# Attention softmax moved off the Pool engine: exponent bias and row sums on ScalarE, normalisation on VectorE

A Trainium2 kernel in raw Bass, reviewed for correctness before it was run.

## The reference

~~~python
import numpy as np
import jax
import jax.numpy as jnp
def _softmax(x, axis=-1):
    return jax.nn.softmax(x, axis=axis)
def _gelu(x):
    return jax.nn.gelu(x, approximate=True)
def _silu(x):
    return jax.nn.silu(x)
def _sigmoid(x):
    return jax.nn.sigmoid(x)
def _layernorm(x, axis=-1, eps=1e-05):
    m = jnp.mean(x, axis=axis, keepdims=True)
    v = jnp.var(x, axis=axis, keepdims=True)
    return (x - m) / jnp.sqrt(v + eps)
def _scatter_add(tgt, idx, src, axis=0):
    return tgt.at[idx].add(src)
def _segment_sum(src, seg, n):
    return jax.ops.segment_sum(src, seg, n)
kernel_name = 'mk_vit_tower_d1_tok_img768_r4_1b4a77'
def setup_inputs(seed: int=0):
    np.random.seed(seed)
    _w = jnp.asarray
    def _rec_inputs():
        import jax
        import jax.numpy as jnp
        _rk = jax.random.key(seed)
        x = -4.65018e-05 + 0.999886 * jax.random.normal(jax.random.fold_in(_rk, 1), (32, 3, 96, 96), jnp.float32)
        return x
    x = _rec_inputs()
    def _L0_tok_setup():
        import jax, jax.numpy as jnp
        import numpy as np
        PATCH = 16
        key = jax.random.key(seed)
        ks = jax.random.split(key, 5)
        bs, C, H, W = (64, 3, 128, 128)
        R, E, P2 = (5, 192, PATCH * PATCH)
        x = jax.random.normal(ks[0], (bs, C, H, W), dtype=jnp.float32)
        W_repr = jax.random.normal(ks[1], (R, C), dtype=jnp.float32) * (1.0 / np.sqrt(C))
        b_repr = jax.random.normal(ks[2], (R,), dtype=jnp.float32) * 0.02
        W_proj = jax.random.normal(ks[3], (R, E, P2), dtype=jnp.float32) * (1.0 / np.sqrt(P2))
        b_proj = jax.random.normal(ks[4], (R, E), dtype=jnp.float32) * 0.02
        return {'x': x, 'W_repr': W_repr, 'b_repr': b_repr, 'W_proj': W_proj, 'b_proj': b_proj}
    _L0_tok_all = _L0_tok_setup()
    _L0_tok_in = {k: v for k, v in _L0_tok_all.items() if k in ('W_repr', 'b_repr', 'W_proj', 'b_proj')}
    del _L0_tok_all
    def _L0_attn_setup():
        import jax, jax.numpy as jnp
        import numpy as np
        DIM = 192
        NUM_HEADS = 12
        DIM_HEAD = 64
        SCALE = 1.0 / DIM_HEAD ** 0.5
        key = jax.random.key(seed)
        k1, k2, k3 = jax.random.split(key, 3)
        x = jax.random.normal(k1, (8, 256, DIM), dtype=jnp.float32)
        W_qkv = jax.random.normal(k2, (3 * NUM_HEADS * DIM_HEAD, DIM), dtype=jnp.float32) * 0.02
        W_out = jax.random.normal(k3, (DIM, NUM_HEADS * DIM_HEAD), dtype=jnp.float32) * 0.02
        return {'x': x, 'W_qkv': W_qkv, 'W_out': W_out}
    _L0_attn_all = _L0_attn_setup()
    _L0_attn_in = {k: v for k, v in _L0_attn_all.items() if k in ('W_qkv', 'W_out')}
    del _L0_attn_all
    def _L0_ffn_setup():
        import jax, jax.numpy as jnp
        import numpy as np
        B, S, D, E = (8, 256, 192, 8)
        F = 4 * D
        key = jax.random.key(seed)
        ks = jax.random.split(key, 5)
        scale = 0.02
        x = jax.random.normal(ks[0], (B, S, D), jnp.float32)
        gate_w = jax.random.normal(ks[1], (D, E), jnp.float32) * scale
        gate_b = jnp.zeros((E,), jnp.float32)
        w1 = jax.random.normal(ks[2], (E, D, F), jnp.float32) * scale
        b1 = jnp.zeros((E, F), jnp.float32)
        w2 = jax.random.normal(ks[3], (E, F, D), jnp.float32) * scale
        b2 = jnp.zeros((E, D), jnp.float32)
        return {'x': x, 'gate_w': gate_w, 'gate_b': gate_b, 'w1': w1, 'b1': b1, 'w2': w2, 'b2': b2}
    _L0_ffn_all = _L0_ffn_setup()
    _L0_ffn_in = {k: v for k, v in _L0_ffn_all.items() if k in ('gate_w', 'gate_b', 'w1', 'b1', 'w2', 'b2')}
    del _L0_ffn_all
    return {'x': x, 'L0_tok_W_repr': _L0_tok_in['W_repr'], 'L0_tok_b_repr': _L0_tok_in['b_repr'], 'L0_tok_W_proj': _L0_tok_in['W_proj'], 'L0_tok_b_proj': _L0_tok_in['b_proj'], 'L0_attn_W_qkv': _L0_attn_in['W_qkv'], 'L0_attn_W_out': _L0_attn_in['W_out'], 'L0_ffn_gate_w': _L0_ffn_in['gate_w'], 'L0_ffn_gate_b': _L0_ffn_in['gate_b'], 'L0_ffn_w1': _L0_ffn_in['w1'], 'L0_ffn_b1': _L0_ffn_in['b1'], 'L0_ffn_w2': _L0_ffn_in['w2'], 'L0_ffn_b2': _L0_ffn_in['b2']}
def reference(x, L0_tok_W_repr, L0_tok_b_repr, L0_tok_W_proj, L0_tok_b_proj, L0_attn_W_qkv, L0_attn_W_out, L0_ffn_gate_w, L0_ffn_gate_b, L0_ffn_w1, L0_ffn_b1, L0_ffn_w2, L0_ffn_b2):
    import jax
    import jax.numpy as jnp
    def _L0_tok_ref(x, W_repr, b_repr, W_proj, b_proj):
        import jax, jax.numpy as jnp
        import numpy as np
        PATCH = 16
        bs, C, H, W = x.shape
        R = W_repr.shape[0]
        ph = pw = PATCH
        h, w = (H // ph, W // pw)
        y = jnp.einsum('bchw,rc->bhwr', x, W_repr) + b_repr
        y = y.reshape(bs, h, ph, w, pw, R)
        y = y.transpose(5, 0, 1, 3, 2, 4).reshape(R, bs, h * w, ph * pw)
        out = jnp.einsum('rbnp,rep->bne', y, W_proj) + b_proj.sum(axis=0)
        return out
    def _L0_attn_ref(x, W_qkv, W_out):
        import jax, jax.numpy as jnp
        import numpy as np
        DIM = 192
        NUM_HEADS = 12
        DIM_HEAD = 64
        SCALE = 1.0 / DIM_HEAD ** 0.5
        B, T, _ = x.shape
        qkv = x @ W_qkv.T
        qkv = qkv.reshape(B, T, 3, NUM_HEADS, DIM_HEAD)
        q, k, v = (qkv[:, :, i].transpose(0, 2, 1, 3) for i in range(3))
        logits = jnp.einsum('bhtd,bhsd->bhts', q, k) / SCALE
        att = jax.nn.softmax(logits, axis=-1)
        o = jnp.einsum('bhts,bhsd->bhtd', att, v)
        cat = o.transpose(0, 2, 1, 3).reshape(B, T, NUM_HEADS * DIM_HEAD)
        return cat @ W_out.T
    def _L0_ffn_ref(x, gate_w, gate_b, w1, b1, w2, b2):
        import jax, jax.numpy as jnp
        import numpy as np
        B, S, D, E = (8, 256, 192, 8)
        F = 4 * D
        orig_shape = x.shape
        xt = x.reshape(-1, x.shape[-1])
        gates = jax.nn.softmax(xt @ gate_w + gate_b, axis=-1)
        expert_idx = jnp.argmax(gates, axis=-1)
        out = jnp.zeros_like(xt)
        n_experts = w1.shape[0]
        for e in range(n_experts):
            h = jax.nn.gelu(xt @ w1[e] + b1[e], approximate=False)
            y = h @ w2[e] + b2[e]
            out = jnp.where((expert_idx == e)[:, None], y, out)
        return out.reshape(orig_shape)
    h = _L0_tok_ref(x, L0_tok_W_repr, L0_tok_b_repr, L0_tok_W_proj, L0_tok_b_proj)
    h = h + _L0_attn_ref(_layernorm(h, axis=-1), L0_attn_W_qkv, L0_attn_W_out)
    h = h + _L0_ffn_ref(_layernorm(h, axis=-1), L0_ffn_gate_w, L0_ffn_gate_b, L0_ffn_w1, L0_ffn_b1, L0_ffn_w2, L0_ffn_b2)
    return h
_drawn_inputs = setup_inputs
def setup_inputs(seed=0):
    import zlib
    import numpy as np
    out = dict(_drawn_inputs(seed))
    spreads = {'L0_ffn_gate_b': (0.0, 0.1), 'L0_ffn_b1': (0.0, 0.726), 'L0_ffn_b2': (0.0, 0.1)}
    factors = {'L0_tok_b_repr': 2.759, 'L0_tok_b_proj': 3.134}
    for name, (base, spread) in spreads.items():
        noise = np.random.default_rng([zlib.crc32(name.encode()), seed]).standard_normal(out[name].shape)
        drawn = base * np.exp(spread * noise) if base else spread * noise
        out[name] = jnp.asarray(drawn.astype(out[name].dtype))
    for name, factor in factors.items():
        out[name] = (out[name] * factor).astype(out[name].dtype)
    return out
~~~

## The kernel before

This version passed the check below.

Parts that the change does not touch are left out, as marked.

~~~python
from contextlib import ExitStack
import numpy as np
import concourse.bass as bass
from concourse import mybir
ALU = mybir.AluOpType
ACT = mybir.ActivationFunctionType
AX = mybir.AxisListType
F32 = mybir.dt.float32
F32R = mybir.dt.float32r
BF16 = mybir.dt.bfloat16
U32 = mybir.dt.uint32
I32 = mybir.dt.int32
IMAGES, CHANNELS, SIDE, PATCH = 32, 3, 96, 16
GRID = SIDE // PATCH
PER_IMAGE = GRID * GRID
TOKENS = IMAGES * PER_IMAGE
REPR, D = 5, 192
HEADS, DH = 12, 64
HD = HEADS * DH
EXPERTS, FF = 8, 768
P = 128
NB = 4
BT = TOKENS // NB
TT = 96
NT = BT // TT
KX = CHANNELS * PATCH * PATCH // P
DA, DB = 128, 64
PAIRS = HEADS // 2
GROUPS = [(0, 108), (108, 108), (216, 72)]
GMAX = 108
HQ = 4
UNITS = [(q, g) for q in range(HEADS // HQ) for g in range(len(GROUPS))]
NU = len(UNITS)
LAG_T, LAG_AV = 2, 3
EPS = 1e-5
LOGIT_SCALE = 8.0
MASKED = -1.0e30
SLOT = 128
FFT = (TOKENS + EXPERTS * (SLOT - 1)) // SLOT
FCH = FF // P
SPARE_ROW = TOKENS
LISTS = EXPERTS * TOKENS
SPARE_SLOTS = 3 * P
PERM_COLS = (LISTS + SPARE_SLOTS) // P
ACC = [0, 1, 2, 3]
SC_BANK, TR_BANK, AV_BANK = 4, 5, 6
# ... lines 47 to 64 left out
OPENING = ([("bias",)] + [("tok", t) for t in range(NT)] + [("xt", t) for t in range(NT)]
           + [("q", 0), ("k", 0), ("q", 1), ("k", 1)] + [("v", g, f) for g in range(3) for f in range(2)])
MIDDLE, FINAL = per_block_products(False), per_block_products(True)
# ... lines 68 to 76 left out
def build(nc, xT, w_proj, w_repr, b_repr, b_proj, w_qkv, w_out, gate_w, gate_b, w1, b1, w2, b2, out):
    table = nc.dram_tensor("token_table", [TOKENS + 1, 2 * D], F32, kind="Internal").ap()
    perm = nc.dram_tensor("expert_lists", [LISTS + SPARE_SLOTS, 1], U32, kind="Internal").ap()
    with ExitStack() as ctx:
        def sb(name, shape, dt=F32):
            return ctx.enter_context(nc.sbuf_tensor(name, shape, dt))
        def sem(name):
            return ctx.enter_context(nc.semaphore(name))
        psum = ctx.enter_context(nc.psum_tensor("psum", [P, 8, 512], F32))
# ... lines 86 to 89 left out
        wb = sb("wb", [P, 2, D])
        bias = sb("bias", [TT, D])
        wqA_hi = sb("wqA_hi", [DA, 3 * HD], F32R)
        wqA_lo = sb("wqA_lo", [DA, 3 * HD], F32R)
# ... lines 94 to 124 left out
        wp = v[:, :, :].rearrange("p g c -> p (g c)")[:, 0:2 * REPR * D].rearrange("p (h r e) -> p h r e", h=2, r=REPR)
        probs = sb("probs", [GMAX, 3, HQ * GMAX])
        probsT = sb("probsT", [GMAX, 3, HQ * GMAX])
        oT = sb("oT", [P, PAIRS, BT])
        top = sb("top", [GMAX, 3, HQ])
        total = sb("total", [GMAX, 3, HQ])
        share = sb("share", [GMAX, 3, HQ])
        rows = sb("rows", [TT, NT, 2 * D])
        xn = rows[:, :, D:2 * D]
# ... lines 134 to 163 left out
        zeros = sb("zeros", [1, 2 * D])
        spare = sb("spare", [P, PERM_COLS], U32)
        xbf = xb[:, :, :].rearrange("p k n -> p (k n)")
        xg = [xbf[:, i * 2 * D:(i + 1) * 2 * D] for i in range(4)]
        fxA = [xn2A[:, 0:SLOT], xn2A[:, SLOT:2 * SLOT]]
        fxB = [xn2B[:, 0:SLOT], xn2B[:, SLOT:2 * SLOT]]
        qTf = qT[:, :, :].rearrange("p k n -> p (k n)")
        kTf = kT[:, :, :].rearrange("p k n -> p (k n)")
        oTf = oT[:, :, :].rearrange("p k n -> p (k n)")
        hid = [qTf[:, 0:FF], qTf[:, FF:2 * FF]]
        hidT = [kTf[:, 0:FF], kTf[:, FF:2 * FF]]
        b2s = kTf[:, 2 * FF:2 * FF + EXPERTS * D].rearrange("p (e d) -> p e d", e=EXPERTS)
        res = [oTf[:, i * D:(i + 1) * D] for i in range(4)]
        yo = [oTf[:, (4 + i) * D:(5 + i) * D] for i in range(4)]
        x_here = sem("x_here")
        wp_here = sem("wp_here")
        wq_here = sem("wq_here")
        wq_hi_ready = sem("wq_hi_ready")
        wq_split = sem("wq_split")
        wo_here = sem("wo_here")
        w12_here = sem("w12_here")
        b2_here = sem("b2_here")
        inits_out = sem("inits_out")
        full = [sem(f"acc_full{i}") for i in ACC]
        free = [sem(f"acc_free{i}") for i in ACC]
        sc_full, sc_free = sem("sc_full"), sem("sc_free")
        tr_full, tr_free = sem("tr_full"), sem("tr_free")
        av_full, av_free = sem("av_full"), sem("av_free")
        top_ready = sem("top_ready")
        shifted = sem("shifted")
        exp_ready = sem("exp_ready")
        share_ready = sem("share_ready")
        probs_ready = sem("probs_ready")
        ln_stats = sem("ln_stats")
        ln_rstd = sem("ln_rstd")
        xn_ready = sem("xn_ready")
        rows_ready = sem("rows_ready")
        hres_ready = sem("hres_ready")
        onehot_ready = sem("onehot_ready")
        place_ready = sem("place_ready")
        rows_sent = sem("rows_sent")
        lists_sent = sem("lists_sent")
        dve_step = sem("dve_step")
        pool_step = sem("pool_step")
        waited = {"dve": sem("dve_waited"), "pool": sem("pool_waited")}
        consts_ready = sem("consts_ready")
        weff_ready = sem("weff_ready")
        tiles_ready = sem("tiles_ready")
        ids_here = [sem(f"ids_here{j}") for j in range(FFT)]
        xg_here = [sem(f"xg_here{i}") for i in range(4)]
        fxt_full, fx_ready = sem("fxt_full"), sem("fx_ready")
        up_full, hid_ready = sem("up_full"), sem("hid_ready")
        hidt_full, hidt_ready = sem("hidt_full"), sem("hidt_ready")
        down_full, y_ready = sem("down_full"), sem("y_ready")
        res_ready = sem("res_ready")
        yo_free = sem("yo_free")
        out_sent = [sem(f"out_sent{i}") for i in range(4)]
        def acc(bank):
            return psum[:, ACC[bank], :]
        def taken(eng, slot):
            bank, before_it = slot
            eng.wait_ge(free[bank], before_it + 1)
        def all_taken(eng, keys, b, opening=False, following=None):
            last = {}
            for key in keys:
                last[product(key, b, opening)[0]] = product(key, b, opening)
            for bank, slot in last.items():
                if following is None or bank != following[0]:
                    taken(eng, slot)
        def complete(eng, slot):
            bank, before_it = slot
            eng.wait_ge(full[bank], before_it + 1)
        def passed(name, eng):
            eng.sem_inc(waited[name], 1)
        def unit(u):
            q, g = UNITS[u]
            return (q, g) + GROUPS[g]
        block = ctx.enter_context(nc.Block())
        @block.sync
        def _(sp):
# ... lines 244 to 266 left out
            with sp.Fori(0, NB - 1) as b:
                body(b, False)
            sp.wait_ge(sc_full, NU * NB)
            sp.dma_start(b2s, b2.partition_broadcast(P)).then_inc(b2_here, 16)
            body(NB - 1, True)
# ... lines 272 to 278 left out
        def _(pe):
# ... lines 280 to 306 left out
            def values(g, f, slot):
                dst = into(slot)
                t0, n = GROUPS[g]
                col = 2 * HD + f * (HD // 2)
                ts, cs = slice(t0, t0 + n), slice(col, col + HD // 2)
                split_product(dst[0:n, 0:HD // 2], [
                    (xnA_hi[:, ts], wqA_hi[:, cs]), (xnA_lo[:, ts], wqA_hi[:, cs]), (xnA_hi[:, ts], wqA_lo[:, cs]),
                    (xnB[:, ts], wqB_hi[:, cs]), (xnB_hi[:, ts], wqB_lo[:, cs])]).then_inc(full[slot[0]], 1)
            def scores(u, b):
                q, g, t0, n = unit(u)
                pe.wait_ge(sc_free, NU * b + u + 1)
                for i in range(2):
                    c = 2 * q + i
                    mm = pe.matmul(psum[0:n, SC_BANK, 2 * i * n:2 * (i + 1) * n], qT[:, c, t0:t0 + n],
                                   kT[:, c, 2 * t0:2 * (t0 + n)], start=True, stop=True)
                mm.then_inc(sc_full, 1)
            def turn_probs(u, b):
                q, g, t0, n = unit(u)
                pe.wait_ge(probs_ready, NU * b + u + 1)
                pe.wait_ge(tr_free, NU * b + u + 1)
                for i in range(HQ):
                    mm = pe.transpose(psum[0:n, TR_BANK, i * n:(i + 1) * n], probs[0:n, u % 3, i * n:(i + 1) * n],
                                      ident[0:n, 0:n])
                mm.then_inc(tr_full, 1)
            def attend(u, b):
                q, g, t0, n = unit(u)
                pe.wait_ge(tr_free, NU * b + u + 2)
                pe.wait_ge(av_free, NU * b + u + 1)
                for i in range(2):
                    c = 2 * q + i
# ... lines 337 to 339 left out
            def project(t, slot, b):
                dst = into(slot)
                pe.wait_ge(av_free, NU * b + NU + 1)
                for c in range(PAIRS):
                    mm = pe.matmul(dst[0:TT, 0:D], oT[:, c, t * TT:(t + 1) * TT], wo[:, c, :],
# ... lines 345 to 372 left out
            pe.wait_ge(weff_ready, 1)
            slot = product(("bias",), 0, opening=True)
            dst = into(slot)
            pe.matmul(dst[0:TT, 0:D], ones[:, :], wb[:, 0, :], start=True, stop=False)
# ... lines 377 to 396 left out
            def body(b, last):
                for s in range(NU + LAG_AV):
                    if s < NU:
                        if s in (3, 6):
                            all_taken(pe, [(w, c) for c in (2 * (s // 3), 2 * (s // 3) + 1) for w in "qk"], b)
# ... lines 402 to 405 left out
                    elif s < 9 and not last:
                        if s == 6:
                            pe.wait_ge(x_here, 16 * b + 32)
                        tokens(s - 6, product(("tok", s - 6), b))
                    if LAG_T <= s < NU + LAG_T:
                        turn_probs(s - LAG_T, b)
                    if s >= LAG_AV:
# ... lines 413 to 495 left out
        def _(act):
            act.sem_inc(tr_free, 1)
            act.sem_inc(av_free, 1)
            act.wait_ge(wq_here, 48)
            act.copy(wqA_hi[:, :], rawA).then_inc(wq_hi_ready, 1)
            act.copy(wqB_hi[:, :], rawB).then_inc(wq_hi_ready, 1)
            act.wait_ge(wq_split, 2)
            act.dma_start(w1A[:, :, :], w1[0:DA, :, :]).then_inc(w12_here, 16)
            act.dma_start(w1B[0:DB, :, :], w1[DA:D, :, :]).then_inc(w12_here, 16)
            act.dma_start(w1B[DB:DB + 1, :, :], b1).then_inc(w12_here, 16)
            act.dma_start(w2s[:, :, :, :], w2).then_inc(w12_here, 16)
            def take_q(c, slot):
                complete(act, slot)
                act.copy(qT[:, c, :], acc(slot[0])[:, 0:BT]).then_inc(free[slot[0]], 1)
            def take_k(c, slot):
                complete(act, slot)
                src = acc(slot[0])
                for i in range(2):
                    rows_ = slice(DH * i, DH * (i + 1))
                    for t0, n, m in ((0, GMAX, 2), (2 * GMAX, BT - 2 * GMAX, 1)):
                        dst = kT[rows_, c, 2 * t0:2 * t0 + 2 * m * n].rearrange("p (g i n) -> p g i n", i=2, n=n)
                        cp = act.copy(dst[:, :, i, :], src[rows_, t0:t0 + m * n].rearrange("p (g n) -> p g n", n=n))
                cp.then_inc(free[slot[0]], 1)
            def take(w, c, slot):
                (take_q if w == "q" else take_k)(c, slot)
            act.wait_ge(consts_ready, 1)
            for c in range(2):
                for w in "qk":
                    take(w, c, product((w, c), 0, opening=True))
            def body(b, last):
                for s in range(NU + LAG_AV):
                    if s < 6:
                        for w, c in step_products(s):
                            take(w, c, product((w, c), b))
                    if LAG_T <= s < NU + LAG_T:
                        u = s - LAG_T
                        q, g, t0, n = unit(u)
                        act.wait_ge(tr_full, NU * b + u + 1)
                        act.copy(probsT[0:n, u % 3, 0:HQ * n], psum[0:n, TR_BANK, 0:HQ * n]).then_inc(tr_free, 1)
                    if s >= LAG_AV:
                        u = s - LAG_AV
                        q, g, t0, n = unit(u)
                        act.wait_ge(av_full, NU * b + u + 1)
                        src = psum[:, AV_BANK, 0:HQ * n].rearrange("p (c i n) -> p c i n", c=2, i=2)
                        for i in range(2):
                            rows_ = slice(DH * i, DH * (i + 1))
                            cp = act.copy(oT[rows_, 2 * q:2 * q + 2, t0:t0 + n], src[rows_, :, i, :])
                        cp.then_inc(av_free, 1)
                    if s < NU:
                        q, g, t0, n = unit(s)
                        act.wait_ge(shifted, NU * b + s + 1)
                        act.activation(probs[0:n, s % 3, 0:HQ * n], probs[0:n, s % 3, 0:HQ * n], ACT.Exp,
                                       scale=LOGIT_SCALE).then_inc(exp_ready, 1)
                    if s >= 10 and not last:
                        take("qk"[s - 10], 0, product(("qk"[s - 10], 0), b))
                if not last:
                    take("q", 1, product(("q", 1), b))
                    take("k", 1, product(("k", 1), b))
                for t in range(NT):
                    slot = product(("gt", t), b)
                    complete(act, slot)
                    act.copy(xn2A[:, t * TT:(t + 1) * TT], acc(slot[0])[:, 0:TT])
                    act.copy(xn2B[0:DB, t * TT:(t + 1) * TT],
                             acc(slot[0])[0:DB, TT:2 * TT]).then_inc(free[slot[0]], 1)
            with act.Fori(0, NB - 1) as b:
                body(b, False)
            body(NB - 1, True)
            def gelu(r, i):
                j = r * 4 + i
                act.wait_ge(up_full, j + 1)
                p2 = i % 2
                act.activation(hid[p2][:, 0:512], psum[:, 2 * p2, :], ACT.Gelu)
                act.activation(hid[p2][:, 512:FF], psum[:, 2 * p2 + 1, 0:FF - 512], ACT.Gelu).then_inc(hid_ready, 1)
            with act.Fori(0, FFT // 4) as r:
                for i in range(4):
                    gelu(r, i)
        @block.vector
        def _(dve):
            steps = [0, 0]
            def own(ins):
                ins.then_inc(dve_step, 1)
                steps[0] += 1
# ... lines 578 to 582 left out
            def layernorm(dst, src, kind, t, n_before):
                dve.wait_ge(ln_rstd, n_before + 1)
                return dve.tensor_scalar(dst, src, mv[:, kind, t, 0:1], rstd[:, kind, t:t + 1],
                                         ALU.subtract, ALU.mult)
            def take_tokens(t, slot, n_before):
                complete(dve, slot)
                dve.tensor_tensor(h[:, t, :], acc(slot[0])[0:TT, 0:D], bias[:, :], ALU.add).then_inc(free[slot[0]], 1)
                taken(dve, slot)
                layernorm_stats(h[:, t, :], 0, t, n_before)
            def take_xnT(t, slot):
# ... lines 593 to 595 left out
                own(dve.tensor_copy(xnB_hi[:, ts], src[0:DB, TT:2 * TT]))
                dve.tensor_tensor(xnA_lo[:, ts], src[:, 0:TT], xnA_hi[:, ts], ALU.subtract)
                dve.tensor_tensor(xnB[DB:2 * DB, ts], src[0:DB, TT:2 * TT], xnB_hi[:, ts],
                                  ALU.subtract).then_inc(free[slot[0]], 1)
            def take_v(g, f, slot):
                t0, n = GROUPS[g]
                complete(dve, slot)
                dve.tensor_copy(v[0:n, g, f * (HD // 2):(f + 1) * (HD // 2)],
# ... lines 604 to 610 left out
            for r in range(REPR):
                if r == 0:
                    ins = dve.tensor_scalar(wb[:, :, :], wp[:, :, r, :], br[:, r:r + 1], None, ALU.mult)
                else:
                    ins = dve.scalar_tensor_tensor(wb[:, :, :], wp[:, :, r, :], br[:, r:r + 1], wb[:, :, :],
                                                   ALU.mult, ALU.add)
                own(ins)
            dve.engine_nop().then_inc(weff_ready, 1)
            for r in range(REPR):
                for c in range(CHANNELS):
                    s = r * CHANNELS + c
                    if r == 0:
                        ins = dve.tensor_scalar(weff[:, c, :, :], wp[:, :, r, :], wr[:, s:s + 1], None, ALU.mult)
                    else:
                        ins = dve.scalar_tensor_tensor(weff[:, c, :, :], wp[:, :, r, :], wr[:, s:s + 1],
                                                       weff[:, c, :, :], ALU.mult, ALU.add)
                own(ins)
            dve.engine_nop().then_inc(weff_ready, 1)
            slot = product(("bias",), 0, opening=True)
            complete(dve, slot)
            dve.tensor_copy(bias[:, :], acc(slot[0])[0:TT, 0:D]).then_inc(free[slot[0]], 1)
            taken(dve, slot)
            for t in range(NT):
                take_tokens(t, product(("tok", t), 0, opening=True), t)
            dve.wait_ge(consts_ready, 1)
            own(dve.tensor_copy(iota[:, :], iota_i[:, :]))
            dve.tensor_scalar(filled[:, :], iota[:, 0:EXPERTS], float(TOKENS), None, ALU.mult)
            own(dve.tensor_copy(tok_f[:, :], tok_i[:, :]))
            for t in range(NT):
                layernorm(xn[:, t, :], h[:, t, :], 0, t, t).then_inc(xn_ready, 1)
            dve.wait_ge(wq_hi_ready, 1)
            dve.tensor_tensor(wqA_lo[:, :], rawA, wqA_hi[:, :], ALU.subtract).then_inc(wq_split, 1)
            dve.wait_ge(wq_hi_ready, 2)
            dve.tensor_tensor(wqB_lo[:, :], rawB[0:DB, :], wqB_hi[0:DB, :], ALU.subtract).then_inc(wq_split, 1)
            for t in range(NT):
                take_xnT(t, product(("xt", t), 0, opening=True))
            for g in range(3):
                for f in range(2):
                    take_v(g, f, product(("v", g, f), 0, opening=True))
            before_blocks = steps[0]
            def body(b, last):
                steps[0] = 0
                steps[1] = before_blocks + b * OWN_PER_BLOCK
                lns = NT + b * 2 * NT
                def finish_sum(u):
                    q, g, t0, n = unit(u)
                    dve.wait_ge(exp_ready, NU * b + u + 1)
                    own(dve.tensor_reduce(total[0:n, u % 3, :], probs[0:n, u % 3, 0:HQ * n]
                                          .rearrange("p (h n) -> p h n", n=n), AX.X, ALU.add))
                    dve.reciprocal(share[0:n, u % 3, :], total[0:n, u % 3, :]).then_inc(share_ready, 1)
                for s in range(NU + 1):
                    if s < NU:
                        q, g, t0, n = unit(s)
                        dve.wait_ge(sc_full, NU * b + s + 1)
                        sc = probs[0:n, s % 3, 0:HQ * n].rearrange("p (h n) -> p h n", n=n)
                        dve.tensor_tensor(sc, psum[0:n, SC_BANK, 0:HQ * n].rearrange("p (h n) -> p h n", n=n),
                                          mask[0:n, 0:n].unsqueeze(1).to_broadcast([n, HQ, n]),
                                          ALU.add).then_inc(sc_free, 1)
                        dve.wait_ge(sc_free, NU * b + s + 2)
                        dve.tensor_reduce(top[0:n, s % 3, :], sc, AX.X, ALU.max).then_inc(top_ready, 1)
                    if s >= 1:
                        finish_sum(s - 1)
                    if not last:
                        if 7 <= s:
                            t = s - 7
                            if t == 0:
                                dve.wait_ge(rows_sent, 16 * b + 16)
                            layernorm(xn[:, t, :], h[:, t, :], 0, t, lns + t).then_inc(xn_ready, 1)
                        if 6 <= s < 9:
                            if s == 6:
                                dve.wait_ge(hres_ready, b + 1)
                            take_tokens(s - 6, product(("tok", s - 6), b), lns + s - 6)
                        if s == 9:
                            for t in range(NT):
                                take_xnT(t, product(("xt", t), b))
                if last:
                    lns -= NT
                if last:
                    dve.wait_ge(rows_sent, 16 * b + 16)
                for t in range(NT + 1):
                    if t < NT:
                        slot = product(("o", t), b)
                        complete(dve, slot)
                        dve.tensor_tensor(rows[:, t, 0:D], acc(slot[0])[0:TT, 0:D], hres[:, t, :],
                                          ALU.add).then_inc(free[slot[0]], 1)
                        taken(dve, slot)
                        layernorm_stats(rows[:, t, 0:D], 1, t, lns + NT + t)
                    if t >= 1:
                        layernorm(rows[:, t - 1, D:2 * D], rows[:, t - 1, 0:D], 1, t - 1,
                                  lns + NT + t - 1).then_inc(rows_ready, 1)
                if not last:
# ... lines 702 to 709 left out
                for t in range(NT):
                    ins = dve.max(lgmax[:, t, :], lg[:, t, :])
                own(ins)
                passed("dve", dve)
# ... lines 714 to 716 left out
                own(dve.tensor_copy(chosen[:, :], lgidx[:, :, 0]))
                dve.tensor_tensor(onehot[:, :, :], iota[:, 0:EXPERTS].unsqueeze(1).to_broadcast([TT, NT, EXPERTS]),
                                  chosen[:, :].unsqueeze(2).to_broadcast([TT, NT, EXPERTS]),
                                  ALU.is_equal).then_inc(onehot_ready, 1)
                if not last:
# ... lines 722 to 726 left out
                own(dve.tensor_tensor(place[:, :, :], rk[0:TT, 0:NT * EXPERTS].rearrange("p (t e) -> p t e", t=NT),
                                      filled[:, :].unsqueeze(1).to_broadcast([TT, NT, EXPERTS]), ALU.add))
                dve.tensor_tensor(filled[:, :], rk[0:TT, NT * EXPERTS:(NT + 1) * EXPERTS], filled[:, :],
                                  ALU.add).then_inc(free[slot[0]], 1)
                own(dve.tensor_tensor(place[:, :, :], place[:, :, :], onehot[:, :, :], ALU.mult))
                own(dve.tensor_reduce(place_f[:, :], place[:, :, :], AX.X, ALU.add))
                dve.wait_ge(lists_sent, 16 * NT * (b + 1))
                dve.tensor_copy(tok_id[:, :], tok_f[:, :])
                dve.tensor_copy(place_i[:, :], place_f[:, :]).then_inc(place_ready, 1)
                own(dve.tensor_scalar(tok_f[:, :], tok_f[:, :], float(BT), None, ALU.add))
                if not last:
                    assert steps[0] == OWN_PER_BLOCK, steps[0]
            with dve.Fori(0, NB - 1) as b:
                body(b, False)
            body(NB - 1, True)
            e8 = iota[0:1, 0:EXPERTS]
            j16 = iota[0:1, 0:FFT].unsqueeze(2).to_broadcast([1, FFT, EXPERTS])
            def over_tiles(row):
                return row.unsqueeze(1).to_broadcast([1, FFT, EXPERTS])
            own(dve.scalar_tensor_tensor(cnt[:, :], e8, -float(TOKENS), filled[0:1, :], ALU.mult, ALU.add))
            own(dve.tensor_scalar(tr[:, 0:9], iota[0:1, 0:9], float(SLOT), None, ALU.mult))
            own(dve.tensor_tensor(steps9[:, :, :], cnt[:, :].unsqueeze(2).to_broadcast([1, EXPERTS, 9]),
                                  tr[:, 0:9].unsqueeze(1).to_broadcast([1, EXPERTS, 9]), ALU.is_gt))
            own(dve.tensor_reduce(ntile[:, :], steps9[:, :, :], AX.X, ALU.add))
            own(dve.tensor_tensor_scan(tend[:, :], ones[0:1, 0:EXPERTS], ntile[:, :], 0.0, ALU.mult, ALU.add))
            own(dve.tensor_tensor(off[:, :], tend[:, :], ntile[:, :], ALU.subtract))
            own(dve.tensor_scalar(off[:, :], off[:, :], -float(SLOT), None, ALU.mult))
            own(dve.scalar_tensor_tensor(off[:, :], e8, float(TOKENS), off[:, :], ALU.mult, ALU.add))
            own(dve.tensor_tensor(grid[:, :, :], over_tiles(tend[:, :]), j16, ALU.is_le))
            own(dve.tensor_reduce(te[:, :], grid[:, :, :], AX.X, ALU.add))
            own(dve.tensor_tensor(grid[:, :, :], over_tiles(e8), te[:, :].unsqueeze(2).to_broadcast([1, FFT, EXPERTS]),
                                  ALU.is_equal))
            own(dve.scalar_tensor_tensor(grid2[:, :, :], j16, float(SLOT), over_tiles(off[:, :]), ALU.mult, ALU.add))
            own(dve.tensor_tensor(grid2[:, :, :], grid2[:, :, :], grid[:, :, :], ALU.mult))
            own(dve.tensor_reduce(tr[:, :], grid2[:, :, :], AX.X, ALU.add))
            own(dve.tensor_scalar(tr2[:, :], te[:, :], float(EXPERTS), float(LISTS), ALU.is_ge, ALU.mult))
            own(dve.tensor_tensor(tr[:, :], tr[:, :], tr2[:, :], ALU.add))
            own(dve.tensor_scalar(te7[:, :], te[:, :], float(EXPERTS - 1), None, ALU.min))
            dve.tensor_copy(tile_row[:, :], tr[:, :])
            dve.memset(fxB[0][DB:DB + 1, :], 1.0)
# ... lines 767 to 769 left out
            def take_x(r, i):
# ... lines 771 to 775 left out
                dve.tensor_tensor(res[i % 4], xg[i % 4][:, 0:D], b2s[:, bass.ds(e, 1), :].rearrange("p o d -> p (o d)"),
                                  ALU.add).then_inc(res_ready, 1)
            def take_hidden(r, i):
                j = r * 4 + i
# ... lines 780 to 782 left out
            def finish(r, i):
# ... lines 784 to 786 left out
                dve.wait_ge(yo_free, j + 1)
                dve.tensor_tensor(yo[i % 4], psum[:, 6, 0:D], res[i % 4], ALU.add).then_inc(y_ready, 1)
            dve.wait_ge(b2_here, 16)
            take_x(0, 0)
# ... lines 791 to 801 left out
        def _(pool):
# ... lines 803 to 824 left out
                               pattern=[[1, TT]], channel_multiplier=-1)
            images = GMAX // PER_IMAGE
            m3 = mask[:, :].rearrange("p (j n) -> p j n", n=PER_IMAGE)
            own(pool.affine_select(out=m3, in_=m3, compare_op=ALU.is_ge, fill=MASKED, base=0,
                                   pattern=[[-PER_IMAGE, images], [0, PER_IMAGE]], channel_multiplier=1))
            pool.affine_select(out=m3, in_=m3, compare_op=ALU.is_ge, fill=MASKED, base=PER_IMAGE - 1,
                               pattern=[[PER_IMAGE, images], [0, PER_IMAGE]],
                               channel_multiplier=-1).then_inc(consts_ready, 1)
            def inverse_std(kind, t, n_before, n_own):
                pool.wait_ge(ln_stats, n_before + 1)
                passed("pool", pool)
                pool.tensor_scalar(veps[:, kind, t:t + 1], mv[:, kind, t, 1:2], EPS, None,
                                   ALU.add).then_inc(pool_step, 1)
                pool.wait_ge(pool_step, n_own)
                pool.tensor_tensor(rstd[:, kind, t:t + 1], veps[:, kind, t:t + 1], minus_half[:, :],
                                   ALU.pow).then_inc(ln_rstd, 1)
            consts = pools[0]
            for t in range(NT):
                inverse_std(0, t, t, consts + t + 1)
            def send_places(n):
                pool.wait_ge(place_ready, n + 1)
                passed("pool", pool)
                for t in range(NT):
                    pool.indirect_dma_start(out=perm, out_offset=bass.IndirectOffsetOnAxis(ap=place_i[:, t:t + 1], axis=0),
                                            in_=tok_id[:, t:t + 1], in_offset=None).then_inc(lists_sent, 16)
            pool.wait_ge(inits_out, 32)
            def body(b, last):
                lns = NT + b * 2 * NT
                for s in range(NU + 1):
                    if s < NU:
                        q, g, t0, n = unit(s)
                        sc = probs[0:n, s % 3, 0:HQ * n].rearrange("p (h n) -> p h n", n=n)
                        pool.wait_ge(top_ready, NU * b + s + 1)
                        pool.tensor_tensor(sc, sc, top[0:n, s % 3, :].unsqueeze(2).to_broadcast([n, HQ, n]),
                                           ALU.subtract).then_inc(shifted, 1)
                    if s >= 1:
                        q, g, t0, n = unit(s - 1)
                        sc = probs[0:n, (s - 1) % 3, 0:HQ * n].rearrange("p (h n) -> p h n", n=n)
                        pool.wait_ge(share_ready, NU * b + s)
                        pool.tensor_tensor(sc, sc, share[0:n, (s - 1) % 3, :].unsqueeze(2).to_broadcast([n, HQ, n]),
                                           ALU.mult).then_inc(probs_ready, 1)
                    if s == 2:
                        pool.wait_ge(xn_ready, NT * b + NT)
                        pool.wait_ge(rows_ready, NT * b + 1)
                        passed("pool", pool)
                        pool.tensor_copy(hres[:, :, :], h[:, :, :]).then_inc(hres_ready, 1)
                    if s == 3:
                        send_places(b)
                    if 6 <= s < 9 and not last:
                        inverse_std(0, s - 6, lns + s - 6, consts + lns + s - 6 + 1)
                after = lns + (0 if last else NT)
                for t in range(NT):
                    inverse_std(1, t, after + t, consts + after + t + 1)
            with pool.Fori(0, NB - 1) as b:
                body(b, False)
            body(NB - 1, True)
            send_places(NB)
            def gather(j):
                pool.wait_ge(ids_here[j], 16)
                if j >= 4:
                    pool.wait_ge(res_ready, j - 3)
                pool.indirect_dma_start(out=xg[j % 4], out_offset=None, in_=table,
                                        in_offset=bass.IndirectOffsetOnAxis(ap=ids[:, j:j + 1], axis=0)
                                        ).then_inc(xg_here[j % 4], 16)
            for j in range(4):
                gather(j)
            for j in range(FFT):
                if j + 4 < FFT:
                    gather(j + 4)
                pool.wait_ge(y_ready, j + 2)
                pool.indirect_dma_start(out=out, out_offset=bass.IndirectOffsetOnAxis(ap=ids[:, j:j + 1], axis=0),
                                        in_=yo[j % 4], in_offset=None, bounds_check=TOKENS - 1,
                                        oob_is_err=False).then_inc(out_sent[j % 4], 16)
                if j >= 2:
                    pool.wait_ge(out_sent[(j - 2) % 4], 16 * ((j - 2) // 4 + 1))
                    pool.sem_inc(yo_free, 1)
            for j in (FFT - 2, FFT - 1):
                pool.wait_ge(out_sent[j % 4], 16 * (j // 4 + 1))
OWN_PER_BLOCK = NU + 3 * NT + 2 + 1 + 1 + 3
def kernel(x, L0_tok_W_repr, L0_tok_b_repr, L0_tok_W_proj, L0_tok_b_proj, L0_attn_W_qkv, L0_attn_W_out,
           L0_ffn_gate_w, L0_ffn_gate_b, L0_ffn_w1, L0_ffn_b1, L0_ffn_w2, L0_ffn_b2):
    from concourse import bacc
    from concourse.bass_utils import run_bass_kernel_spmd
    half = PATCH // 2
    per = IMAGES // NB
    arrays = {
        "xT": np.asarray(x).reshape(NB, per, CHANNELS, GRID, 2, half, GRID, PATCH)
        .transpose(0, 5, 7, 2, 4, 1, 3, 6).reshape(NB, P, KX, BT),
        "w_proj": np.asarray(L0_tok_W_proj).reshape(REPR, D, 2, P).transpose(3, 2, 0, 1),
        "w_repr": np.asarray(L0_tok_W_repr).reshape(REPR * CHANNELS),
        "b_repr": np.asarray(L0_tok_b_repr),
        "b_proj": np.asarray(L0_tok_b_proj),
        "w_qkv": np.asarray(L0_attn_W_qkv).T,
        "w_out": np.asarray(L0_attn_W_out).T.reshape(PAIRS, P, D).transpose(1, 0, 2),
        "gate_w": np.asarray(L0_ffn_gate_w),
        "gate_b": np.asarray(L0_ffn_gate_b).reshape(1, EXPERTS),
        "w1": np.asarray(L0_ffn_w1).transpose(1, 0, 2),
        "b1": np.asarray(L0_ffn_b1).reshape(1, EXPERTS, FF),
        "w2": np.asarray(L0_ffn_w2).reshape(EXPERTS, FCH, P, D).transpose(2, 0, 1, 3),
        "b2": np.asarray(L0_ffn_b2),
    }
    nc = bacc.Bacc("TRN2", target_bir_lowering=False, num_devices=1)
    args = []
    for name in arrays:
        arrays[name] = np.ascontiguousarray(arrays[name])
        args.append(nc.dram_tensor(name, arrays[name].shape, F32, kind="ExternalInput").ap())
    args.append(nc.dram_tensor("out", [TOKENS, D], F32, kind="ExternalOutput").ap())
    build(nc, *args)
# ... lines 933 to 935 left out
~~~

## The change

The softmax of each attention unit used Pool twice, once to subtract the row maximum and once to multiply by the reciprocal sum. The new version has VectorE turn the maximum into `-LOGIT_SCALE * max`. ScalarE takes that as the per-row bias of its Exp and returns each head's row sum through `accum_out`. VectorE then does the reciprocal and the scaling itself, so two Pool passes, one VectorE reduction and the semaphores `shifted` and `share_ready` go away, and Pool keeps the layer-norm inverse, the residual copy and the DMAs.

~~~diff
--- before.py
+++ after.py
@@ -189,11 +189,9 @@
         sc_full, sc_free = sem("sc_full"), sem("sc_free")
         tr_full, tr_free = sem("tr_full"), sem("tr_free")
         av_full, av_free = sem("av_full"), sem("av_free")
         top_ready = sem("top_ready")
-        shifted = sem("shifted")
         exp_ready = sem("exp_ready")
-        share_ready = sem("share_ready")
         probs_ready = sem("probs_ready")
         ln_stats = sem("ln_stats")
         ln_rstd = sem("ln_rstd")
         xn_ready = sem("xn_ready")
@@ -542,11 +540,14 @@
                             cp = act.copy(oT[rows_, 2 * q:2 * q + 2, t0:t0 + n], src[rows_, :, i, :])
                         cp.then_inc(av_free, 1)
                     if s < NU:
                         q, g, t0, n = unit(s)
-                        act.wait_ge(shifted, NU * b + s + 1)
-                        act.activation(probs[0:n, s % 3, 0:HQ * n], probs[0:n, s % 3, 0:HQ * n], ACT.Exp,
-                                       scale=LOGIT_SCALE).then_inc(exp_ready, 1)
+                        act.wait_ge(top_ready, NU * b + s + 1)
+                        for i in range(HQ):
+                            head = probs[0:n, s % 3, i * n:(i + 1) * n]
+                            ex = act.activation(head, head, ACT.Exp, bias=top[0:n, s % 3, i:i + 1],
+                                                scale=LOGIT_SCALE, accum_out=total[0:n, s % 3, i:i + 1])
+                        ex.then_inc(exp_ready, 1)
                     if s >= 10 and not last:
                         take("qk"[s - 10], 0, product(("qk"[s - 10], 0), b))
                 if not last:
                     take("q", 1, product(("q", 1), b))
@@ -651,14 +652,15 @@
             def body(b, last):
                 steps[0] = 0
                 steps[1] = before_blocks + b * OWN_PER_BLOCK
                 lns = NT + b * 2 * NT
-                def finish_sum(u):
+                def normalise(u):
                     q, g, t0, n = unit(u)
                     dve.wait_ge(exp_ready, NU * b + u + 1)
-                    own(dve.tensor_reduce(total[0:n, u % 3, :], probs[0:n, u % 3, 0:HQ * n]
-                                          .rearrange("p (h n) -> p h n", n=n), AX.X, ALU.add))
-                    dve.reciprocal(share[0:n, u % 3, :], total[0:n, u % 3, :]).then_inc(share_ready, 1)
+                    own(dve.reciprocal(share[0:n, u % 3, :], total[0:n, u % 3, :]))
+                    ex = probs[0:n, u % 3, 0:HQ * n].rearrange("p (h n) -> p h n", n=n)
+                    dve.tensor_tensor(ex, ex, share[0:n, u % 3, :].unsqueeze(2).to_broadcast([n, HQ, n]),
+                                      ALU.mult).then_inc(probs_ready, 1)
                 for s in range(NU + 1):
                     if s < NU:
                         q, g, t0, n = unit(s)
                         dve.wait_ge(sc_full, NU * b + s + 1)
@@ -666,11 +668,13 @@
                         dve.tensor_tensor(sc, psum[0:n, SC_BANK, 0:HQ * n].rearrange("p (h n) -> p h n", n=n),
                                           mask[0:n, 0:n].unsqueeze(1).to_broadcast([n, HQ, n]),
                                           ALU.add).then_inc(sc_free, 1)
                         dve.wait_ge(sc_free, NU * b + s + 2)
-                        dve.tensor_reduce(top[0:n, s % 3, :], sc, AX.X, ALU.max).then_inc(top_ready, 1)
+                        own(dve.tensor_reduce(top[0:n, s % 3, :], sc, AX.X, ALU.max))
+                        dve.tensor_scalar(top[0:n, s % 3, :], top[0:n, s % 3, :], -LOGIT_SCALE, None,
+                                          ALU.mult).then_inc(top_ready, 1)
                     if s >= 1:
-                        finish_sum(s - 1)
+                        normalise(s - 1)
                     if not last:
                         if 7 <= s:
                             t = s - 7
                             if t == 0:
@@ -850,20 +854,8 @@
             pool.wait_ge(inits_out, 32)
             def body(b, last):
                 lns = NT + b * 2 * NT
                 for s in range(NU + 1):
-                    if s < NU:
-                        q, g, t0, n = unit(s)
-                        sc = probs[0:n, s % 3, 0:HQ * n].rearrange("p (h n) -> p h n", n=n)
-                        pool.wait_ge(top_ready, NU * b + s + 1)
-                        pool.tensor_tensor(sc, sc, top[0:n, s % 3, :].unsqueeze(2).to_broadcast([n, HQ, n]),
-                                           ALU.subtract).then_inc(shifted, 1)
-                    if s >= 1:
-                        q, g, t0, n = unit(s - 1)
-                        sc = probs[0:n, (s - 1) % 3, 0:HQ * n].rearrange("p (h n) -> p h n", n=n)
-                        pool.wait_ge(share_ready, NU * b + s)
-                        pool.tensor_tensor(sc, sc, share[0:n, (s - 1) % 3, :].unsqueeze(2).to_broadcast([n, HQ, n]),
-                                           ALU.mult).then_inc(probs_ready, 1)
                     if s == 2:
                         pool.wait_ge(xn_ready, NT * b + NT)
                         pool.wait_ge(rows_ready, NT * b + 1)
                         passed("pool", pool)
@@ -899,9 +891,9 @@
                     pool.wait_ge(out_sent[(j - 2) % 4], 16 * ((j - 2) // 4 + 1))
                     pool.sem_inc(yo_free, 1)
             for j in (FFT - 2, FFT - 1):
                 pool.wait_ge(out_sent[j % 4], 16 * (j // 4 + 1))
-OWN_PER_BLOCK = NU + 3 * NT + 2 + 1 + 1 + 3
+OWN_PER_BLOCK = 2 * NU + 3 * NT + 2 + 1 + 1 + 3
 def kernel(x, L0_tok_W_repr, L0_tok_b_repr, L0_tok_W_proj, L0_tok_b_proj, L0_attn_W_qkv, L0_attn_W_out,
            L0_ffn_gate_w, L0_ffn_gate_b, L0_ffn_w1, L0_ffn_b1, L0_ffn_w2, L0_ffn_b2):
     from concourse import bacc
     from concourse.bass_utils import run_bass_kernel_spmd
~~~

## The check

The check is the build for the chip, then a run in the instruction-level simulator with its race detector on. The run must end, and the outputs must be finite and agree with the reference within bounds. The ways it can end:

A. it passes
B. a data race: two accesses to the same memory (SBUF, PSUM or DRAM) that nothing orders, a PSUM bank conflict among them
C. a semaphore race: a wait that different increments can meet, or an increment or clear that is not ordered with a wait and can change what the wait sees
D. deadlock or hang: instructions wait on each other for ever, whether the build finds the cycle, the simulator stops, or the run times out
E. NaN or inf turns up in an output or on the way
F. wrong values: finite, but they differ from the reference by more than the check allows
G. a read of memory that was never written or still holds another tile's data, or an access out of bounds
H. the build refuses the kernel: no space, an operand or instruction that the hardware rules do not allow, or a check of the builder such as low-precision accumulation
I. the chip stops the program with an error

## The review, before the run

Sizes: TOKENS = 1152, NB = 4, BT = 288, NT = 3, NU = 9. `probs`, `top`, `total` and `share` rotate by `u % 3`, and 9 is a multiple of 3, so the rotation continues cleanly across blocks.

**Order that Pool used to carry (least trusted).** Pool still runs `pool.tensor_copy(hres[:, :, :], h[:, :, :]).then_inc(hres_ready, 1)` at its step 2 of every block. VectorE reads `hres` in `dve.tensor_tensor(rows[:, t, 0:D], acc(slot[0])[0:TT, 0:D], hres[:, t, :], ALU.add)`.

The only visible wait on the copy is `dve.wait_ge(hres_ready, b + 1)`, and it stands under `if not last:`. It covers blocks 0, 1 and 2 (values 1 to 3). The value 4, from the copy in block 3, is waited for nowhere in the shown code.

Before the change, block 3 was ordered indirectly. Pool's subtract for unit 3 followed the copy and incremented `shifted`. ScalarE waited on `shifted`, and VectorE waited on `exp_ready`. Now `top_ready` goes straight from VectorE to ScalarE, and `probs_ready` comes from VectorE.

A replacement path in block 3 would have to come through one of these, or through the `free` semaphore that `taken(dve, slot)` waits on, which VectorE and ScalarE raise:
- `sc_full`, `sc_free`, `exp_ready` and `dve_step`: PE, ScalarE and VectorE only.
- `rows_sent` at 16*3+16: the table stores of earlier blocks.
- `complete(dve, slot)` for `("o", t)`: PE's projection, behind `av_free` from ScalarE.
- `ln_rstd`: does come from Pool, but is first waited for in `layernorm` for t-1 = 0. That runs in the t = 1 trip, after the `hres` reads for t = 0 and t = 1.
- `lists_sent`: waited for later still.

So `hres[:, 0, :]` and `hres[:, 1, :]` are read in the last block with nothing ordering them after Pool's write. Pool will probably be early in simulated time, so values may well be right, but a detector that follows semaphores should report the pair. Hidden lines could hold another wait, but none are omitted on VectorE's path between the unit loop and this read.

**The opposite direction on `hres`.** Pool's overwrite is safe. It waits `rows_ready` at `NT * b + 1`, which follows the previous block's reads; `xn_ready` covers `h`.

**`top`.** The reduction is wrapped in `own`, so the in-place `tensor_scalar` has its wait. ScalarE reads after `top_ready`. The rewrite three units later follows `normalise(s - 3)`, which waited on `exp_ready`. Safe.

**`total`.** ScalarE writes all four columns, and the increment is on the last activation of an in-order engine, the pattern of the existing `cp.then_inc`. The next overwrite follows a `top_ready` issued after the old reciprocal's `own`. Safe.

**`share` and `probs`.** The reciprocal is `own`ed before the multiply. PE waits on `probs_ready`, still nine per block. Reuse of a `probs` slot is behind `sc_full` of unit s, which PE issues after `turn_probs(s - 3)`. Safe.

**Counts.** `own` gains one call per unit for the maximum, and the reciprocal's call replaces that of the removed sum: 2*NU, matching `OWN_PER_BLOCK`. `pool_step` is untouched, since the removed Pool instructions never incremented it.

**Deadlock.** `normalise(s - 1)` stands where `finish_sum(s - 1)` stood and waits for the same `exp_ready`. Pool lost waits and gained none. No new cycle.

**Other Pool state.** `veps`, `rstd` and `mv` remain ordered by `ln_stats`, `ln_rstd`, `xn_ready` and `rows_ready`. `place_i` and `tok_id` remain ordered by `place_ready` and `lists_sent`.

**Numerics.** Multiplying by 8 is exact in fp32, so `8*sc - 8*max` rounds to the same value as the former `8*(sc - max)`. Masked entries near -8e30 stay finite and give zero. Only the summation order may differ. Expert choice should hold.

**Operands.** Bias and `accum_out` are `[n, 1]` fp32 slices starting at partition 0, as ScalarE takes them.

A 0.08, B 0.84, C 0.02, D 0.01, E 0.01, F 0.02, G 0.01, H 0.01, I 0.00

Forecast: B.

## The result

The version failed with a data race.

~~~text
RaceCondition: Single-core race (core 0)
READ(hres) without proper synchronization with prior op WRITE(hres) which is Pool instruction #77, but this READ is only synchronized with Pool instructions through #76.
Prior Instruction I-3240 :  PL TensorCopy out=[dt.float32@hres_set:[[576, 96], [1, 576]]] in=[dt.float32@h_set:[[576, 96], [1, 576]]]  update:S[hres_ready]++1
Current Instruction I-2757 : DVE TensorTensor wait:S[acc_full1]>=31 out=[dt.float32@rows_set:[[1152, 96], [1, 192]]] in=[dt.float32@psum_set+512:[[4096, 96], [1, 192]], dt.float32@hres_set:[[576, 96], [1, 192]]] op=AluOpType.add  update:S[acc_free1]++1
~~~

## The repair

A later version passed the same check. Against the failing version:

~~~diff
--- before.py
+++ after.py
@@ -684,18 +684,19 @@
                             if s == 6:
                                 dve.wait_ge(hres_ready, b + 1)
                             take_tokens(s - 6, product(("tok", s - 6), b), lns + s - 6)
                         if s == 9:
                             for t in range(NT):
                                 take_xnT(t, product(("xt", t), b))
                 if last:
                     lns -= NT
                 if last:
+                    dve.wait_ge(hres_ready, NB)
                     dve.wait_ge(rows_sent, 16 * b + 16)
                 for t in range(NT + 1):
                     if t < NT:
                         slot = product(("o", t), b)
                         complete(dve, slot)
                         dve.tensor_tensor(rows[:, t, 0:D], acc(slot[0])[0:TT, 0:D], hres[:, t, :],
                                           ALU.add).then_inc(free[slot[0]], 1)
                         taken(dve, slot)
                         layernorm_stats(rows[:, t, 0:D], 1, t, lns + NT + t)
~~~

## Why

**The fault.** In every block Pool copies the residual at its step 2: `pool.tensor_copy(hres[:, :, :], h[:, :, :]).then_inc(hres_ready, 1)`. VectorE reads it after the attention units, in `dve.tensor_tensor(rows[:, t, 0:D], acc(slot[0])[0:TT, 0:D], hres[:, t, :], ...)`. VectorE's only visible wait on the copy is `dve.wait_ge(hres_ready, b + 1)`, and it stands under `if not last:`, just before `take_tokens` overwrites `h`. With NB = 4 it runs for b = 0, 1, 2 and asks for 1, 2 and 3. The last block takes no new tokens, so it skips the wait, yet it still reads `hres`.

**What used to cover block 3.** In the earlier version Pool's subtract for unit 3 came after the copy in Pool's order and incremented `shifted`. ScalarE waited on `shifted` before the Exp and then raised `exp_ready`. VectorE waited on `exp_ready` in `finish_sum`. That chain carried the copy to VectorE as a side effect. The change makes ScalarE wait on VectorE's own `top_ready`, and VectorE now raises `probs_ready`. No semaphore of the softmax passes through Pool any more.

**The message.** The tool names Pool's `TensorCopy` into `hres`, which updates `hres_ready`, as Pool instruction #77. It says VectorE is synchronised with Pool only through #76. The reading instruction waits on `acc_full1` alone. Its `hres` and `rows` operands carry no column offset, while the PSUM operand prints `+512`, so this is t = 0.

The next printed wait on Pool in that loop is `ln_rstd`, inside `layernorm` for t-1 = 0 in the t = 1 trip. In the last block `lns` is 3 + 18 - 3 = 18, so the wait is for 18 + 3 + 0 + 1 = 22. Pool raises `ln_rstd` 3 times before the blocks and 6 times in each of the first three, 21 in all. The 22nd comes after block 3's copy. The t = 2 read is therefore ordered, but the t = 0 read is not.

**The repair.** The one added line is `dve.wait_ge(hres_ready, NB)` under `if last:`, ahead of the loop that reads `hres`. There is one increment per block, and the first three blocks give 3, so only block 3's copy can bring the count to 4. The read now follows the write, and the later version passed the check. This is a real order, so it cures the race and does not merely quiet the detector. The `rows_sent` wait below it is unchanged and has no part in this, since it guards `rows` against earlier stores.

The wait adds no cycle, as the passing run confirms. The copy waits on `xn_ready` for 3 * 3 + 3 = 12, which the opening and the first three blocks supply, and on `rows_ready`. Neither needs the reads that the new wait holds back.

**What is not settled.** The tool's message names one bad pair. Whether the t = 1 read was also unordered depends on lines left out, the definition of `layernorm_stats` among them. No run shows whether the failing version would have given wrong numbers.

## On a chip

It could do harm: the Trainium skill's page "Trainium Architecture — The Big Picture" says that the engines run independently and that unsynchronised access to the same memory is a real hazard. If Pool fell behind, VectorE could add the previous block's residual to the last block's attention output, with nothing in the code to stop it. By the code the copy comes early in the block and the read after nine attention units, so this would probably be rare; no chip run is shown.

## The review in hindsight

The forecast was right, and for the right pair of accesses. The step that decided it was counting the waits on the copy against its increments: "The value 4, from the copy in block 3, is waited for nowhere in the shown code." The review then rebuilt the old chain through `shifted` and `exp_ready`, and checked each remaining semaphore for a replacement path before settling on a race.

It also placed the `ln_rstd` wait correctly, after the reads for t = 0 and t = 1 in code order. One claim goes slightly further than the evidence. That `hres[:, 1, :]` is unordered too rests on `layernorm_stats` for t = 0 holding no wait on Pool, and the definition of that helper is left out. The tool's report covers only t = 0.

## What to carry to other kernels

When work is moved off an engine, list everything that engine still does, and for each buffer it still writes find the wait that orders every reader. A semaphore removed with the moved work may have ordered unrelated writes of the same engine. Check the peeled last trip separately: a wait under `if not last:` covers one use, while the buffer may be read in the last trip as well. Counting increments against the highest value waited for shows an increment that nobody waits for.
